# A change to a kernel

A Trainium2 kernel in raw Bass. Each change is traced through the code before it is run; then its result is given, and at the end why.

## The inputs

From the reference program:

~~~python
kernel_name = 'mk_early_fusion_d2_tok_img256_r4_02622d'
~~~

The reference program's inputs, by name, type and shape:

~~~text
x: float32 [8, 3, 64, 64]
txt: float32 [8, 77, 64]
L0_tok_ln1_g: float32 [192]
L0_tok_ln1_b: float32 [192]
L0_tok_W1: float32 [192, 64]
L0_tok_b1: float32 [64]
L0_tok_ln2_g: float32 [64]
L0_tok_ln2_b: float32 [64]
L0_tok_Wp1: float32 [64, 64]
L0_tok_bp1: float32 [64]
L0_tok_lnp_g: float32 [64]
L0_tok_lnp_b: float32 [64]
L0_tok_Wp2: float32 [64, 64]
L0_tok_bp2: float32 [64]
L0_attn_ln_g: float32 [64]
L0_attn_ln_b: float32 [64]
L0_attn_w_qkv: float32 [64, 768]
L0_attn_w_out: float32 [256, 64]
L0_attn_b_out: float32 [64]
L0_attn_res_kernel: float32 [8, 1, 33, 1]
L0_ffn_Wr: float32 [64, 8]
L0_ffn_br: float32 [8]
L0_ffn_ln_g: float32 [8, 64]
L0_ffn_ln_b: float32 [8, 64]
L0_ffn_W1: float32 [8, 64, 256]
L0_ffn_b1: float32 [8, 256]
L0_ffn_W2: float32 [8, 256, 64]
L0_ffn_b2: float32 [8, 64]
L1_attn_e: float32 [4, 512, 64]
L1_attn_p: float32 [512, 64]
L1_attn_ln_scale: float32 [64]
L1_attn_W_q: float32 [8, 64, 64]
L1_attn_W_k: float32 [8, 64, 64]
L1_attn_W_v: float32 [8, 64, 64]
L1_attn_W_o: float32 [64, 512]
L1_attn_gamma: float32 [1, 8, 1, 1]
L1_ffn_sW1: float32 [64, 64]
L1_ffn_sb1: float32 [64]
L1_ffn_sW2: float32 [64, 128]
L1_ffn_sb2: float32 [128]
L1_ffn_sW3: float32 [128, 64]
L1_ffn_sb3: float32 [64]
L1_ffn_eW1: float32 [4, 64, 128]
L1_ffn_eb1: float32 [4, 128]
L1_ffn_eW2: float32 [4, 128, 64]
L1_ffn_eb2: float32 [4, 64]
L1_ffn_eW3: float32 [4, 64, 64]
L1_ffn_eb3: float32 [4, 64]
L1_ffn_gW: float32 [64, 4]
L1_ffn_gb: float32 [4]
~~~

## The kernel

This version passes the check below. Parts that the changes do not touch are left out, as marked.

~~~python
import itertools
from contextlib import ExitStack
import numpy as np
import concourse.bass as bass
from concourse import mybir
F32 = mybir.dt.float32
F32R = mybir.dt.float32r
ALU = mybir.AluOpType
ACT = mybir.ActivationFunctionType
AX = mybir.AxisListType
B = 8
D = 64
NI = 64
NX = 77
COPIES = 3
N = COPIES * NI + NX
# ... lines 17 to 20 left out
NL = LM - ZL + 1
U = NI + NX + 1
UT = U // 2
BP = B // 2
KP = 96
UL = U + KP
H = 8
DH = 32
SC = DH ** -0.5
TAPS = 33
HALO = TAPS // 2
T0W = (COPIES - 1) * NI + UT + HALO
T1C = (COPIES - 1) * NI + UT - HALO
CW = 304
# ... lines 35 to 41 stand in the diff
E0 = 8
EH = 256
E1 = 4
ROOT = float(np.sqrt(ZL))
SIG = 11.0 / 16.0
N_S = -3.5 * SIG
S_D = 27.0 / 32.0
# ... lines 49 to 88 left out
W_P1, W_P2, W_QKV, W_S1, W_S2, W_E1, W_Q, W_K, W_VT, W_OT, W_F1 = (
    0, 64, 128, 1664, 1728, 1856, 2368, 2880, 3392, 3904, 4416)
W_W = 4416 + E0 * EH
QKV = 3 * H * DH
# ... lines 93 to 97 left out
def program(nc, xpatch, txt, w1, ln1, vec, mat, wide, const, taps, out):
    with ExitStack() as ctx:
        def sb(name, shape, dt=F32):
            return ctx.enter_context(nc.sbuf_tensor(name, shape, dt))
        sems = {}
        def sem(name):
            if name not in sems:
                sems[name] = nc.alloc_semaphore(name=name)
            return sems[name]
# ... lines 107 to 110 left out
        PS = ctx.enter_context(nc.psum_tensor("PS", [128, 8, 512], F32))
        CO = sb("CO", [128, C_W])
        VE = sb("VE", [128, V_W])
        MA = sb("MA", [128, W_Q])
        MF = sb("MF", [128, E0 * EH])
        MQ = sb("MQ", [128, 2 * H * D])
        HALVES = (slice(0, D), slice(D, 128))
        WI = sb("WI", [128, X_W])
        ident = CO[:, C_ID:C_ID + 128]
        NG = sb("NG", [128, H + 2])
        FB1 = sb("FB1", [128, 2 * E0])
        WU = sb("WU", [1, 3])
        ZK = sb("ZK", [128, 512], F32R)
        CD = sb("CD", [128, D])
        WV = sb("WV", [128, H * D])
        WQ = sb("WQ", [128, H * D])
        W2 = sb("W2", [128, 2, H, D])
# ... lines 128 to 135 stand in the diff
        def fs(name, shape, dt=F32):
            return first.enter_context(nc.sbuf_tensor(name, shape, dt))
        TP = fs("TP", [128, H, T0W + N - T1C])
        HU = fs("HU", [128, BP, U])
        XL = fs("XL", [128, BP, U])
        MV = fs("MV", [D, W_F1 - W_VT])
        HX = fs("HX", [128, BP, U])
        XAP = fs("XAP", [128, BP, UL])
        def spin(n, bank=7, low=0):
            for _ in range(n):
                if low:
                    nc.tensor.matmul(PS[low:128, bank, 0:256], ZK[:, 0:128 - low].bitcast(F32), ZK[:, 0:256].bitcast(F32),
                                     start=True, stop=True)
                else:
                    nc.tensor.matmul(PS[:, bank, :], ZK[:, 0:128], ZK[:, :], start=True, stop=True)
# ... lines 151 to 154 left out
        S = ExitStack()
        def ts(name, shape, dt=F32):
            return S.enter_context(nc.sbuf_tensor(name, shape, dt))
# ... lines 158 to 183 left out
        with nc.Block() as block:
            @block.sync
            def _(sp):
# ... lines 187 to 191 left out
                sp.dma_start(MA[:, 0:W_QKV], mat[:, 0:W_QKV]).then_inc(sem("token_mats"), 16)
                sp.dma_start(HU[:, :, NI:NI + NX], txt.rearrange("f (b n) -> f b n", b=BP)).then_inc(sem("text"), 16)
                sp.dma_start(MA[:, W_QKV:W_Q], mat[:, W_QKV:W_Q]).then_inc(sem("mats"), 16)
# ... lines 195 to 208 left out
            def _(act):
# ... lines 210 to 214 left out
                def centred(k, dst, src, rows):
                    act.wait_ge(sem("w_sum"), k + 1)
                    nc.scalar.mul(MN[0:rows, k:k + 1], MN[0:rows, k:k + 1], 1.0 / D).then_inc(sem("w_mean"), 1)
                    act.wait_ge(sem("w_mean"), k + 1)
                    nc.scalar.activation(dst[:, :], src, ACT.Identity, bias=MN[0:rows, k:k + 1]).then_inc(sem("w_cent"), 1)
# ... lines 220 to 222 left out
                nc.scalar.mul(V3[:, 1:2], VE[:, V_BA:V_BA + 1], (GRP - 1.0) / GRP).then_inc(sem("third"), 1)
                centred(0, WCA, W1A[:, :], 128)
                nc.scalar.mul(WGA[:, :], WCA[:, :], G1A[:, 0:1]).then_inc(sem("w_prep"), 1)
                centred(1, WCB, W1B[:, :], D)
                nc.scalar.mul(WGB[:, :], WCB[:, :], G1B[:, 0:1]).then_inc(sem("w_prep"), 1)
# ... lines 228 to 236 left out
                nc.scalar.copy(CB[:, 0:1], PS[:, 3, 0:1]).then_inc(sem("b1"), 1)
# ... lines 238 to 244 left out
                nc.scalar.mul(PG1[:, :], PC1[:, :], VE[:, V_G2:V_G2 + 1]).then_inc(sem("p1_prep"), 1)
                act.wait_ge(sem("bp1_mm"), 1)
                nc.scalar.copy(CB[:, 1:2], PS[:, 6, 0:1]).then_inc(sem("bp1"), 1)
# ... lines 248 to 258 left out
                for c in range(2):
                    act.wait_ge(sem("a_cent"), c + 1)
                    nc.scalar.activation(AQ[:, c, :], PS[:, 1 + c, 0:2 * U], ACT.Square).then_inc(sem("a_sq"), 1)
# ... lines 262 to 274 left out
                for c in range(2):
                    s = slice(2 * c, 2 * c + 2)
                    act.wait_ge(sem("a_norm"), c + 1)
                    nc.scalar.activation(XAP[:, s, 0:U - 1],
                                         A2[:, c, :].rearrange("p (b n) -> p b n", b=2)[:, :, 0:U - 1], ACT.Identity,
                                         scale=VE[:, V_GA:V_GA + 1], bias=VE[:, V_BA:V_BA + 1])
                    act.wait_ge(sem("a_pooled"), c + 1)
                    nc.scalar.activation(XAP[:, s, one + 1:one + 90], PL[:, s, 1:90], ACT.Identity, scale=V3[:, 0:1],
                                         bias=VE[:, V_BA:V_BA + 1])
                    nc.scalar.activation(XAP[:, s, one:one + 1], PL[:, s, 0:1], ACT.Identity, scale=V3[:, 0:1],
                                         bias=V3[:, 1:2])
                act.wait_ge(sem("wides"), 16)
                nc.scalar.mul(NG[:, :], WI[:, X_GAM:X_GAM + H + 2], -1.0)
            @block.gpsimd
            def _(pool):
# ... lines 290 to 296 stand in the diff
                pool.wait_ge(sem("text"), 16)
                pool.wait_ge(sem("stream"), 1)
                nc.gpsimd.tensor_scalar(HX[:, :, :], HU[:, :, :], VE[:, V_BO:V_BO + 1], None, ALU.add)
            @block.tensor
            def _(pe):
# ... lines 302 to 304 left out
                spin(8)
# ... lines 306 to 381 left out
            def _(dve):
                v = nc.vector
                dve.wait_ge(sem("w1_in"), 80)
                v.tensor_reduce(MN[:, 0:1], W1A[:, :], AX.X, ALU.add, negate=True).then_inc(sem("w_sum"), 1)
                v.tensor_reduce(MN[0:D, 1:2], W1B[:, :], AX.X, ALU.add, negate=True).then_inc(sem("w_sum"), 1)
                dve.wait_ge(sem("p_mean"), 1)
                v.tensor_tensor(XC0[:, :], XA0[:, :], PS[:, 0, :], ALU.subtract).then_inc(sem("p_cent"), 1)
                v.tensor_tensor(XC1[:, :], XA1[:, :], PS[0:D, 0, :], ALU.subtract).then_inc(sem("p_cent"), 1)
                dve.wait_ge(sem("token_mats"), 16)
                v.tensor_reduce(MN[:, 2:3], MA[:, W_P1:W_P1 + D], AX.X, ALU.add, negate=True).then_inc(sem("w_sum"), 1)
# ... lines 392 to 409 left out
                for c in range(2):
                    dve.wait_ge(sem("a_sq"), c + 1)
                    v.tensor_copy(AC[:, c, :], PS[:, 1 + c, 0:2 * U]).then_inc(sem("a_kept"), 1)
# ... lines 413 to 419 left out
                for c in range(2):
                    dve.wait_ge(sem("a_spread"), c + 1)
                    v.tensor_tensor(A2[:, c, :], AC[:, c, :], PS[:, 5 + c, 0:2 * U], ALU.mult).then_inc(sem("a_norm"), 1)
# ... lines 423 to 427 left out
                    v.tensor_reduce(PL[:, s, 21:22], a2[:, :, NI - 2:NI], AX.X, ALU.add).then_inc(sem("a_ends"), 1)
# ... lines 429 to 445 left out
        def within(name, rows, n):
            own = flat[0:rows, places[name] - sizes[name]:places[name]]
# ... lines 448 to 468 left out
        def logits(p, weights, n, bank=LOGITS):
# ... lines 470 to 494 left out
        def high_weights(p, n, bank):
            return nc.scalar.copy(WT[0:2 * n, p, :], PS[0:2 * n, bank, 0:NP])
        def low_weights(p, n, bank):
            return nc.vector.tensor_tensor(WT[32:32 + 2 * n, p, :], PS[0:2 * n, bank, 0:NP], WT[0:2 * n, p, :], ALU.subtract)
        def router_read(dve, tag, bias, n):
# ... lines 500 to 507 left out
            nc.vector.tensor_reduce(RM[:, 0, :], L, AX.X, ALU.max).then_inc(sem(tag + "_read"), 1)
# ... lines 509 to 511 left out
        def router_dve(dve, tag, n, gates):
# ... lines 513 to 534 left out
            if gates:
# ... lines 536 to 538 left out
                v.tensor_tensor(D_, T, wide(RM[:, 2, :]), ALU.subtract).then_inc(sem(tag + "_gsub"), 1)
# ... lines 540 to 617 left out
        S = ExitStack()
        QM = ts("QM", [128, 2, UL])
        KM = ts("KM", [128, 2, UL])
        VU = ts("VU", [128, 3, 2, H * DH])
        M3 = ts("M3", [NL, 2, 4])
        E3 = ts("E3", [NL, H, U])
        Z3 = ts("Z3", [NL, 4, H])
        P3 = ts("P3", [128, 2, H, NL])
        M1 = ts("M1", [UT, 4, 4])
        E1_ = ts("E1_", [UT, H, 2, NL])
        P1 = ts("P1", [UT, 2 * H, NL])
        Z1 = ts("Z1", [UT, 3, 2 * H])
        PT = ts("PT", [128, 2, H, U])
# ... lines 631 to 637 stand in the diff
        DD = ts("DD", [NL, 2, 4, NL])
        EE = ts("EE", [NL, 2, 2 * H, NL])
        MX = ts("MX", [NL, 4, 4])
# ... lines 641 to 660 stand in the diff
            return W_QKV + b % 2 * QKV
        def bank(b, x):
            return x + 4 if b == 0 else x
        def value_bank(b):
            return 3 if b else 5
        def quad(b, rows, width):
            return PS[0:rows, bank(b, 0):bank(b, 0) + 4, 0:width]
        with nc.Block() as block:
            @block.tensor
            def _(pe):
                def project(b):
                    if b > 1:
# ... lines 673 to 691 stand in the diff
                        pe.wait_ge(sem("f_pt"), 2)
                    pe.wait_ge(sem("f_q"), upto(b, 1, 1))
                    pe.wait_ge(sem("f_k"), upto(b, 1, 1))
# ... lines 695 to 697 left out
                    for hh in range(2):
                        for r in range(4):
                            rows = slice(32 * r, 32 * r + 32)
                            last = nc.tensor.matmul(PS[0:NL, bank(b, r), hh * U:(hh + 1) * U], QM[rows, hh, U:U + NL],
                                                    KM[rows, hh, 0:U], start=True, stop=True)
# ... lines 703 to 726 left out
                def weigh(b):
                    pe.wait_ge(sem("f_p3"), upto(b, 2, 2))
                    for hh in range(2):
                        for t in range(2):
                            for r in range(4):
                                h = 4 * hh + r
                                last = nc.tensor.matmul(PS[32 * r:32 * r + 32, bank(b, 0), hh * NL:(hh + 1) * NL],
                                                        VU[:, b % 3, t, h * DH:(h + 1) * DH], P3[:, t, h, :],
                                                        start=t == 0, stop=t == 1, skip_group_check=True)
                    last.then_inc(sem("f_wt"), 1)
                def turn_weighed(b):
                    pe.wait_ge(sem("f_wx"), upto(b, 1, 1))
                    for hh in range(2):
                        last = nc.tensor.transpose(PS[0:NL, bank(b, 1), hh * 128:(hh + 1) * 128], WX[:, hh, :], ident)
                    last.then_inc(sem("f_w"), 1)
# ... lines 742 to 753 stand in the diff
                            e = 2 * g + half
                            last = nc.tensor.matmul(PS[32 * g:32 * g + 32, TAIL, half * EH:(half + 1) * EH],
                                                    VE[0:D, V_FB + e:V_FB + e + 1].broadcast_to([D, 32]),
                                                    MF[0:D, e * EH:(e + 1) * EH], start=True, stop=True, skip_group_check=True)
                    last.then_inc(sem("fb1_mm"), 1)
                def ffn_bias_turned():
                    pe.wait_ge(sem("fb1_row"), 1)
                    for k in range(4):
                        last = nc.tensor.matmul(PS[:, TAIL, 4 * k:4 * k + 4], rows[:, k * 128:(k + 1) * 128], ident[:, 0:128:32],
                                                start=True, stop=True)
                    last.then_inc(sem("fb1_col"), 1)
                def value_out():
                    for h in range(H):
                        for o in range(2):
                            last = nc.tensor.matmul(PS[o * D:(o + 1) * D, TAIL + 1, h * D:(h + 1) * D],
# ... lines 769 to 774 stand in the diff
                        pe.wait_ge(sem("fb1"), 1)
# ... lines 776 to 789 stand in the diff
                            pe.wait_ge(sem("f_st"), upto(b, STEPS, 2 * it - 1 + q))
                        else:
                            pe.wait_ge(sem("f_y0"), upto(b, 2, q + 1))
# ... lines 793 to 801 stand in the diff
                        pe.wait_ge(sem("f_u"), upto(b, 1, 1))
                        pe.wait_ge(sem("f_pt"), upto(b, 2, 2))
# ... lines 804 to 808 left out
                    for c, h in heads:
                        nc.tensor.matmul(PS[c:c + 32, TAIL + hh, 0:COPIES * NI], UU[:, b % 2, h, :],
                                         PT[:, b % 2, h, 0:NI].unsqueeze(1).broadcast_to([128, COPIES, NI]),
                                         start=True, stop=False, skip_group_check=True)
# ... lines 813 to 833 left out
                def centred():
                    pe.wait_ge(sem("f_pt"), upto(B - 1, 2, 2))
# ... lines 836 to 911 left out
                def scores(p):
# ... lines 913 to 916 left out
                    for g in range(4):
                        o, hh = divmod(g, 2)
                        for r in range(4):
                            rows = slice(32 * r, 32 * r + 32)
# ... lines 921 to 923 left out
                def sums(i):
                    pe.wait_ge(sem("n_a"), i + 1)
                    for h in range(H):
                        c = i * H + h
                        last = nc.tensor.matmul(PS[KP:128, SUMS, c // DH * NL:(c // DH + 1) * NL],
# ... lines 929 to 934 stand in the diff
                scores(0)
                proj(1, 1)
# ... lines 937 to 943 left out
                spin(2, SCORES, 96)
# ... lines 945 to 953 left out
                spin(2, SCORES, 96)
# ... lines 955 to 960 left out
                weigh(0)
                sums(7)
# ... lines 963 to 969 stand in the diff
                attend(B - 1, 0)
                attend(B - 1, 1)
                pe.wait_ge(sem("d_step"), 1)
                spin(2, NORMS)
                out_proj(B - 1)
                spin(4, NORMS)
# ... lines 976 to 978 left out
                pe.wait_ge(sem("d_squared"), BP)
                variances(BP - 1, 1, KT * (BP - 1)).then_inc(sem("d_var"), 1)
# ... lines 981 to 986 stand in the diff
                                  ).then_inc(sem("f_q"), 1)
                def exps3(b, first=0, end=H):
                    act.wait_ge(sem("f_m3"), upto(b, 1, 1))
                    for h in range(first, end):
                        r, hh = h % 4, h // 4
                        last = nc.scalar.activation(E3[:, h, :], PS[0:NL, bank(b, r), hh * U:(hh + 1) * U], ACT.Exp,
# ... lines 993 to 995 left out
                def exps1(b, k):
# ... lines 997 to 1001 left out
                    for r in (2 * k, 2 * k + 1):
                        for hh in range(2):
                            for t in range(2):
                                h, c = 4 * hh + r, (2 * hh + t) * NL
                                last = nc.scalar.activation(E1_[:, h, t, :], PS[0:UT, r, c:c + NL], ACT.Exp,
# ... lines 1007 to 1009 left out
                def turned3(b):
                    for t in range(2):
                        act.wait_ge(sem("f_t3"), upto(b, 2, t + 1))
                        src = PS[0:UT, bank(b, 2 * t):bank(b, 2 * t) + 2, 0:4 * NL]
                        dst = P3[0:UT, t, :, :].rearrange("p (k g) n -> p k (g n)", k=2)
                        nc.scalar.mul(dst, src, CO[0:UT, C_KW + t:C_KW + t + 1]).then_inc(sem("f_p3"), 1)
# ... lines 1016 to 1023 stand in the diff
                        act.wait_ge(sem("f_out"), upto(b - 1, 1, 1))
                    nc.scalar.copy(OC[:, :, :], PS[:, TAIL:TAIL + 2, 0:N]).then_inc(sem("f_oo"), 1)
                def weighed(b):
                    act.wait_ge(sem("f_wt"), upto(b, 1, 1))
                    nc.scalar.copy(WX[:, :, :], PS[:, bank(b, 0), 0:2 * NL].rearrange("p (k n) -> p k n", k=2)
# ... lines 1029 to 1033 left out
                def prepared(e):
                    if e == 0:
                        act.wait_ge(sem("fb1_mm"), 1)
                    if e == 10:
                        act.wait_ge(sem("wvo_mm"), 1)
                        nc.scalar.copy(WV[:, :], PS[:, TAIL + 1, :]).then_inc(sem("wvo"), 1)
                    elif e < E0:
                        own = slice(e * EH, (e + 1) * EH)
                        nc.scalar.mul(MF[:, own], MF[:, own], VE[:, V_FG + e:V_FG + e + 1])
                    elif e == 8:
                        nc.scalar.copy(SEL[:, :], CO[:, C_SEL:C_SEL + E0 * D])
                    else:
                        nc.scalar.mul(CD[:, :], CO[:, C_DROP:C_DROP + D], VE[:, V_LS:V_LS + 1]).then_inc(sem("cd"), 1)
                def opened(b):
                    if b > 1:
# ... lines 1049 to 1063 stand in the diff
                            else:
# ... lines 1065 to 1071 stand in the diff
                        if b == 0 and it == 0:
                            exps1(0, 1)
                        for k in (2 * it, 2 * it + 1):
                            for piece in PREPARED.get(k, ()) if b == 0 else ():
                                prepared(piece)
                            if b and k == 4:
# ... lines 1078 to 1083 stand in the diff
                            if b == B - 1:
                                for work in NORM.get(k, ()):
                                    work()
# ... lines 1087 to 1103 left out
                def weights_kept(k):
# ... lines 1105 to 1107 left out
                    else:
                        dst = (WR_[:, :, :, :].rearrange("p w h d -> p (w h d)"), W2[:, 0, :, :].rearrange("p h d -> p (h d)"),
# ... lines 1110 to 1115 left out
                def copied(p, part):
# ... lines 1117 to 1120 left out
                    dst = QL[:, p % 3, 2 * part:2 * part + 2, :, :]
                    if part:
                        nc.scalar.copy(dst, src).then_inc(sem("n_qk"), 1)
                    else:
                        nc.scalar.mul(dst, src, SC).then_inc(sem("n_qk"), 1)
# ... lines 1126 to 1158 left out
                act.wait_ge(sem("n_pad"), PADS)
# ... lines 1160 to 1162 left out
                act.wait_ge(sem("n_rck"), 1)
# ... lines 1164 to 1172 left out
            def _(pool):
                def normal1(b):
                    pool.wait_ge(sem("f_z1"), upto(b, 2, 2))
                    pool.wait_ge(sem("f_e10"), upto(b, 1, 1))
                    if b:
                        pool.wait_ge(sem("f_t1"), upto(b - 1, 2, 2))
# ... lines 1179 to 1194 stand in the diff
                    p, own = i // 2, slice(i % 2 * H, (i % 2 + 1) * H)
                    pool.wait_ge(sem("n_zr"), p + 1)
                    pool.wait_ge(sem("n_e0"), p + 1)
                    nc.gpsimd.tensor_tensor(AA[0:NL, i, :, 0:NL], EE[:, p % 2, own, :],
                                            ZR[:, p % 2, own].unsqueeze(2).broadcast_to([NL, H, NL]),
# ... lines 1200 to 1202 left out
                nc.gpsimd.memset(VU[D:128, :, :, :], 0.0).then_inc(sem("n_pad"), 1)
                pool.wait_ge(sem("n_pad"), 1)
                nc.gpsimd.memset(SL[:, :], 0.0).then_inc(sem("n_slide"), 1)
# ... lines 1206 to 1212 stand in the diff
                    pool.wait_ge(sem("n_pad"), k + 2)
                for i in range(B):
# ... lines 1215 to 1218 left out
            def _(dve):
                v = nc.vector
                def key(b):
                    dve.wait_ge(sem("f_pk"), upto(b, 1, 1))
                    v.tensor_copy(KM[:, :, :], PS[:, bank(b, 2), 0:2 * UL].rearrange("p (j n) -> p j n", j=2)
                                  ).then_inc(sem("f_k"), 1)
                def value(b):
                    dve.wait_ge(sem("f_v"), upto(b, 1, 1))
# ... lines 1227 to 1235 left out
                def top1(b):
                    dve.wait_ge(sem("f_s1"), upto(b, 1, 1))
                    for k in range(2):
                        own = slice(2 * k, 2 * k + 2)
                        v.tensor_reduce(M1[:, own, :], PS[0:UT, own, 0:4 * NL].rearrange("p r (g n) -> p r g n", g=4), AX.X,
                                        ALU.max, negate=True).then_inc(sem("f_m1x"), 1)
                def total3(b):
                    dve.wait_ge(sem("f_e3"), upto(b, 1, 1))
                    v.tensor_reduce(Z3[:, 0, :], E3[:, :, 0:NI], AX.X, ALU.add).then_inc(sem("f_z3"), 1)
# ... lines 1245 to 1266 left out
                def small(b):
                    dve.wait_ge(sem("f_w"), upto(b, 1, 1))
                    dve.wait_ge(sem("f_r3"), upto(b, 1, 1))
                    v.tensor_tensor(AA[0:NL, b, :, SMALL], PS[0:NL, bank(b, 1), 0:H * DH].rearrange("p (g n) -> p g n", g=H),
                                    Z3[:, 2, :].unsqueeze(2).broadcast_to([NL, H, DH]), ALU.mult).then_inc(sem("f_w0"), 1)
                def residual(b):
                    own = HX[HALVES[b % 2], b // 2, :]
# ... lines 1274 to 1306 left out
                        normalised(p, p).then_inc(sem("d_done"), 1)
                NORM = {2: (kept_early,), 7: (inverted,), 10: (ranked_first,),
# ... lines 1309 to 1322 stand in the diff
                                        inverse1(b + 1)
# ... lines 1324 to 1331 stand in the diff
                            if b == 0 and k == 3:
                                dve.wait_ge(sem("fb1_mm"), 1)
                                v.tensor_copy(rows, PS[:, TAIL, :]).then_inc(sem("fb1_row"), 1)
                            if b == 0 and k == 5:
                                dve.wait_ge(sem("fb1_col"), 1)
                                v.tensor_tensor(FB1[:, :].rearrange("p (g k) -> p g k", k=4),
                                                PS[:, TAIL, 0:2 * E0].rearrange("p (k g) -> p g k", g=4),
# ... lines 1339 to 1352 left out
                def shifted(i):
                    dve.wait_ge(sem("n_score"), i + 1)
                    v.tensor_reduce(MX[:, :, :], score, AX.X, ALU.max, negate=True).then_inc(sem("n_max"), 1)
# ... lines 1356 to 1392 left out
                sums = PS[KP:128, SUMS, 0:B * H // DH * NL].rearrange("p (g n) -> p g n", n=NL)
                dve.wait_ge(sem("n_sums"), B)
                v.tensor_reduce(CX[:, 0:1], sums[:, :, 1:NL], AX.XY, ALU.max).then_inc(sem("n_top"), 1)
                v.tensor_reduce(CX[:, 1:2], sums[:, :, 0], AX.X, ALU.max).then_inc(sem("n_top"), 1)
                dve.wait_ge(sem("n_top"), 2)
                v.scalar_tensor_tensor(out=CX[:, 2:3], in0=CX[:, 1:2], scalar=1.0 / ROOT, in1=CX[:, 0:1],
                                       op0=ALU.mult, op1=ALU.max).then_inc(sem("n_top"), 1)
                dve.wait_ge(sem("n_top"), 3)
# ... lines 1401 to 1407 stand in the diff
                v.tensor_scalar(RCK[:, :], RC[:, :], SIG, None, ALU.mult).then_inc(sem("n_rck"), 1)
                for b in range(B):
# ... lines 1410 to 1415 left out
        WT = sb("WT", [128, BP, NP], F32R)
        WG = sb("WG", [128, BP, NP])
# ... lines 1418 to 1422 left out
        S = ExitStack()
        PAIRS = E0 // 2
        STEPS, LAG, HOLD = BP * PAIRS, 2, 4
# ... lines 1426 to 1464 left out
        with nc.Block() as block:
            @block.tensor
            def _(pe):
# ... lines 1468 to 1569 left out
                def scores(b, m):
# ... lines 1571 to 1574 left out
                    for t in range(2 if m < LAST else 1):
# ... lines 1576 to 1581 left out
                        else:
                            for j in range(2):
                                for r, c in diagonal:
                                    last = nc.tensor.matmul(PS[HALVES[c], 1 + r, 0:NP], ZT[HALVES[r], b, 32 - 32 * j:96 - 32 * j],
                                                            PR[HALVES[r], b % 2, 2 * c + j, :], start=j == 0, stop=j == 1,
                                                            skip_group_check=True)
                        last.then_inc(sem("d_s"), 1)
                def weigh(b, m):
# ... lines 1590 to 1594 left out
                    for k in range(2 if m < LAST else 1):
                        need(pe, ("d_e", 10 * b + 2 * m + (k + 1 if m < LAST else 2)))
                        h = (m + 4 * k) * D
                        for r, t in diagonal:
                            last = nc.tensor.matmul(PS[HALVES[t], ACC[r], 0:NP],
                                                    VM[HALVES[r], b % 2, t, h:h + D] if m < LAST else VR[HALVES[r], b % 2, t, :],
                                                    EX[HALVES[r], n, k, t, :], start=m == k == 0, stop=m == LAST,
                                                    skip_group_check=True)
# ... lines 1603 to 1692 left out
            def _(act):
# ... lines 1694 to 1717 left out
                def values(n):
                    need(act, ("d_v", n + 1), ("d_pv", UNITS * (n - 1)))
                    nc.scalar.copy(VM[:, n % 2, :, :], PS[:, MADE:MADE + 2, :]).then_inc(sem("d_vm"), 1)
# ... lines 1721 to 1755 left out
                for s in range(STEPS):
# ... lines 1757 to 1768 left out
                    if s == LAG - 1:
                        for p in range(BP):
                            need(act, ("r_turned", p + 1), ("clear", 2))
                            nc.scalar.copy(WG[0:E0, p, :], PS[0:E0, 4 + p, 0:NP]).then_inc(sem("r_high"), 1)
# ... lines 1773 to 1789 left out
                own, other = HALVES[(B - 1) % 2], HALVES[B % 2]
                nc.scalar.copy(RU[own, :], RS[other, :]).then_inc(sem("d_turn"), 1)
            @block.vector
            def _(dve):
# ... lines 1794 to 1911 left out
                v.tensor_tensor(mine, RS[HALVES[o], :], mine, ALU.add).then_inc(sem("d_own"), 1)
                need(dve, ("d_own", B), ("d_turn", B))
                v.tensor_tensor(mine, RU[HALVES[o], :], mine, ALU.add).then_inc(sem("d_res"), 1)
            @block.gpsimd
            def _(pool):
# ... lines 1917 to 1925 left out
                def residual(b):
                    i, o = divmod(b, 2)
                    mine, own, other = HT[HALVES[o], i, 0:N], HALVES[o], HALVES[1 - o]
                    need(pool, ("d_acc", b + 1))
                    nc.gpsimd.tensor_tensor(mine, RS[own, :], mine, ALU.add).then_inc(sem("d_own"), 1)
                    pool.wait_ge(sem("d_own"), b + 1)
                    nc.gpsimd.tensor_copy(RU[own, :], RS[other, :]).then_inc(sem("d_turn"), 1)
                    pool.wait_ge(sem("d_turn"), b + 1)
                    nc.gpsimd.tensor_tensor(mine, RU[own, :], mine, ALU.add).then_inc(sem("d_res"), 1)
# ... lines 1935 to 1963 left out
        S = ExitStack()
# ... lines 1965 to 1983 left out
        for use in ORDER:
# ... lines 1985 to 1992 left out
        with nc.Block() as block:
# ... lines 1994 to 2127 left out
            def _(act):
# ... lines 2129 to 2142 left out
                def gate(p, q):
# ... lines 2144 to 2147 left out
                    nc.scalar.copy(GB[:, p % 2, q, :, :], PS[:, bank:bank + 2, 0:NP]).then_inc(sem("g_act"), 1)
# ... lines 2149 to 2184 left out
                for k in range(2):
                    need(act, filled("turn", k))
                    for m in range(2):
                        high_weights(2 * k + m, E1, banks("turn", k) + m).then_inc(sem("k_high"), 1)
# ... lines 2189 to 2302 left out
~~~

## The check

Each version is built for the chip and then run in the instruction-level simulator with its race detector on. The run must end, and the outputs must be finite and agree with the reference within bounds. A version can fail by a data race, a semaphore race, a deadlock, NaN or inf, wrong values, a read of memory that it has not written, or a refusal by the build. The simulator fills memory that was never written with NaN and refuses most reads of bytes that still belong to an earlier tile.

## Change 1, to the kernel above

~~~diff
--- before.py
+++ after.py
@@ -35,7 +35,9 @@
 NP = 270
 TT = 90
 NT = 3
-SW = NL + DH
+NW = 96
+SW = NW + DH
+TURNS = [[(j, (j + m) % 4) for j in range(4)] for m in range(4)]
 ITERS = 6
 EPS = 1e-5
 PF = 192
@@ -128,8 +130,10 @@
         WR_ = sb("WTURN", [128, 2, H // 2, D])
         MM = sb("MM", [128, H // 2 * D])
         SEL = sb("SEL", [128, E0 * D], F32R)
-        RC = sb("RC", [NL, 1])
-        RCK = sb("RCK", [NL, 1])
+        WQH = sb("WQH", [128, QKV], F32R)
+        WQL = sb("WQL", [128, QKV], F32R)
+        RC = sb("RC", [128, 1])
+        RCK = sb("RCK", [128, 1])
         HT = sb("HT", [128, B // 2, NP])
         AA = sb("AA", [128, B, H, SW])
         first = ExitStack()
@@ -290,7 +294,7 @@
                 nc.gpsimd.memset(ZK[:, :].bitcast(F32), 0.0).then_inc(sem("idle_tile"), 1)
                 pool.wait_ge(sem("idle_tile"), 1)
                 for k, pad in enumerate((HU[:, :, U - 1:U], XAP[:, :, U - 1:U + 1], XAP[:, :, U + NL:UL], HT[:, :, N:NP],
-                                         AA[D:128, :, :, :])):
+                                         AA[:, :, :, :])):
                     nc.gpsimd.memset(pad, 0.0).then_inc(sem("zeroed"), 1)
                     pool.wait_ge(sem("zeroed"), k + 1)
                 pool.wait_ge(sem("w1_in"), 80)
@@ -631,7 +635,7 @@
         ST = ts("ST", [128, 2, H, SW])
         NN = ts("NN", [128, H, SW])
         STD = ts("STD", [128, 3 * 8 * KP])
-        SA, TD = (STD[0:NL, k * H * SW:(k + 1) * H * SW].rearrange("p (h n) -> p h n", h=H) for k in range(2))
+        SA, TD = (STD[:, k * H * SW:(k + 1) * H * SW].rearrange("p (h n) -> p h n", h=H) for k in range(2))
         UU = ts("UU", [128, 2, H, DH])
         OC = ts("OC", [128, 2, N])
         QL = STD[:, :].rearrange("p (s j b n) -> p s j b n", s=3, j=4, b=2)
@@ -641,20 +645,21 @@
         ZZ = ts("ZZ", [NL, 2, 3, 2 * H])
         ZR = ts("ZR", [NL, 2, 2 * H])
         CX = ts("CX", [DH, 3])
-        CT = ts("CT", [NL, 1])
+        CT = ts("CT", [128, 1])
         CG = ts("CG", [DH, DH])
-        ON = ts("ON", [DH, NL])
+        ON = ts("ON", [DH, 128])
         SL = ts("SL", [NL, 2 * DH - 1])
         WX = ts("WX", [128, 2, NL])
+        XS = ts("XS", [128, UL], F32R)
         SCORES, PROJ, PINV, TAIL = 0, (4, 7), 4, 6
         rows = HU[:, :, :].rearrange("p b n -> p (b n)")[:, 0:2 * EH]
         SUMS, TOPS = 3, 4
         NORMS = 3
-        PADS = 6
+        PADS = 2
         STEPS = 2 * ITERS
         heads4 = lambda x: x.rearrange("p (g n) -> p g n", g=4)
         by_row = lambda x: x.rearrange("p (k r) n -> p r k n", k=2)
-        SMALL = slice(NL, SW)
+        SMALL = slice(NW, SW)
         def upto(b, n, k):
             return b * n + k
         def qkv(b):
@@ -673,19 +678,30 @@
                         pe.wait_ge(sem("f_pt"), upto(b - 1, 2, 2))
                     elif b:
                         pe.wait_ge(sem("f_e1"), 2)
+                    if b > 1:
+                        pe.wait_ge(sem("f_xl"), b - 1)
                     for j in range(4):
-                        last = nc.tensor.matmul(PS[:, bank(b, 1 + j // 2), (j % 2) * UL:(j % 2 + 1) * UL],
-                                                MA[:, qkv(b) + j * 128:qkv(b) + (j + 1) * 128], XAP[:, b // 2, :],
-                                                start=True, stop=True)
+                        dst = PS[:, bank(b, 1 + j // 2), (j % 2) * UL:(j % 2 + 1) * UL]
+                        if b > 1:
+                            nc.tensor.matmul(dst, WQH[:, j * 128:(j + 1) * 128], XS[:, :], start=True, stop=False)
+                            last = nc.tensor.matmul(dst, WQL[:, j * 128:(j + 1) * 128], XS[:, :], start=False, stop=True)
+                        else:
+                            last = nc.tensor.matmul(dst, MA[:, qkv(b) + j * 128:qkv(b) + (j + 1) * 128], XAP[:, b // 2, :],
+                                                    start=True, stop=True)
                         if j % 2:
                             last.then_inc(sem("f_pk" if j == 3 else "f_pq"), 1)
                 def values(b):
                     if b == 0:
                         pe.wait_ge(sem("f_q"), 1)
                     for t in range(2):
-                        last = nc.tensor.matmul(PS[0:UT, value_bank(b), t * 256:(t + 1) * 256],
-                                                XAP[:, b // 2, t * UT:(t + 1) * UT],
-                                                MA[:, qkv(b) + 512:qkv(b) + 768], start=True, stop=True)
+                        dst = PS[0:UT, value_bank(b), t * 256:(t + 1) * 256]
+                        if b > 1:
+                            x = XS[:, t * UT:(t + 1) * UT]
+                            nc.tensor.matmul(dst, x, WQH[:, 512:768], start=True, stop=False)
+                            last = nc.tensor.matmul(dst, x, WQL[:, 512:768], start=False, stop=True)
+                        else:
+                            last = nc.tensor.matmul(dst, XAP[:, b // 2, t * UT:(t + 1) * UT],
+                                                    MA[:, qkv(b) + 512:qkv(b) + 768], start=True, stop=True)
                     last.then_inc(sem("f_v"), 1)
                 def scores3(b):
                     if b == 1:
@@ -742,12 +758,17 @@
                 def turn1(b):
                     pe.wait_ge(sem("f_p1"), upto(b, 1, 1))
                     pe.wait_ge(sem("f_w0"), upto(b, 1, 1))
-                    for h in range(H):
+                    for q in range(2):
                         for t in range(2):
-                            c = h % 2 * U + t * UT
-                            last = nc.tensor.transpose(PS[0:NL, h // 2, c:c + UT], P1[:, 2 * h + t, :], ident[0:UT, 0:UT])
-                        if h % 4 == 3:
-                            last.then_inc(sem("f_t1"), 1)
+                            for m in range(3):
+                                w = min(32, NL - 32 * m)
+                                for k, g in TURNS[m]:
+                                    h = 4 * q + k
+                                    c = h % 2 * U + t * UT
+                                    last = nc.tensor.matmul(PS[32 * g:32 * g + w, h // 2, c:c + UT],
+                                                            P1[:, 2 * h + t, 32 * m:32 * m + w], ident[0:UT, 0:UT],
+                                                            start=True, stop=True, skip_group_check=True)
+                        last.then_inc(sem("f_t1"), 1)
                 def ffn_bias():
                     for half in range(2):
                         for g in range(4):
@@ -769,6 +790,11 @@
                                                     MV[:, M_VT + h * D:M_VT + (h + 1) * D],
                                                     MV[:, M_OT + h * D:M_OT + (h + 1) * D], start=True, stop=True)
                     last.then_inc(sem("wvo_mm"), 1)
+                def blanks(bank):
+                    for k, g in TURNS[3]:
+                        nc.tensor.matmul(PS[32 * g:32 * g + 32, bank, k * SW:(k + 1) * SW], ZK[:, 0:32].bitcast(F32),
+                                         ZK[:, 0:SW].bitcast(F32),
+                                         start=True, stop=True)
                 def start(b):
                     pe.wait_ge(sem("f_w0"), upto(b, 1, 1))
                     if b == 1:
@@ -776,14 +802,20 @@
                         pe.wait_ge(sem("wvo"), 1)
                     if b > 1:
                         pe.wait_ge(sem("f_res"), upto(b - 2, 3, 3))
+                    if b == 0:
+                        blanks(PINV)
+                        blanks(PINV + 1)
                     for q in range(2):
-                        for h in range(4 * q, 4 * q + 4):
-                            last = nc.tensor.matmul(PS[0:NL, TAIL + q, h % 4 * SW:(h % 4 + 1) * SW],
-                                                    AA[:, b, h, 0:NL], AA[:, b, h, :], start=True, stop=True)
+                        blanks(TAIL + q)
+                        for m in range(3):
+                            for k, g in TURNS[m]:
+                                last = nc.tensor.matmul(PS[32 * g:32 * g + 32, TAIL + q, k * SW:(k + 1) * SW],
+                                                        AA[:, b, 4 * q + k, 32 * m:32 * m + 32], AA[:, b, 4 * q + k, :],
+                                                        start=True, stop=True)
                         last.then_inc(sem("f_m0"), 1)
                 def step(b, it, n):
                     for q in range(2):
-                        c0 = NL if n and it == ITERS - 1 else 0
+                        c0 = NW if n and it == ITERS - 1 else 0
                         if n:
                             pe.wait_ge(sem("f_n"), upto(b, STEPS, 2 * it + q + 1))
                         elif it:
@@ -793,9 +825,11 @@
                             if b:
                                 pe.wait_ge(sem("f_st"), upto(b - 1, STEPS, STEPS - 1 + q))
                         x = NN if n else ST[:, b % 2, :, :]
-                        for h in range(4 * q, 4 * q + 4):
-                            last = nc.tensor.matmul(PS[0:NL, PINV + q, h % 4 * SW + c0:(h % 4 + 1) * SW],
-                                                    x[:, h, 0:NL], x[:, h, c0:SW], start=True, stop=True)
+                        for m in range(3):
+                            for k, g in TURNS[m]:
+                                h = 4 * q + k
+                                last = nc.tensor.matmul(PS[32 * g:32 * g + 32, PINV + q, k * SW + c0:(k + 1) * SW],
+                                                        x[:, h, 32 * m:32 * m + 32], x[:, h, c0:SW], start=True, stop=True)
                         last.then_inc(sem("f_m2" if n else "f_m1"), 1)
                 def attend(b, hh):
                     if hh == 0:
@@ -929,6 +963,8 @@
                                                 SL[:, DH - 1 - c % DH:2 * DH - 1 - c % DH], AA[0:NL, i, h, 0:NL],
                                                 start=c == 0, stop=c == B * H - 1, skip_group_check=True)
                     last.then_inc(sem("n_sums"), 1)
+                for k in range(4):
+                    spin(1, k)
                 proj(0, 0)
                 proj(0, 1)
                 proj(1, 0)
@@ -963,7 +999,7 @@
                 turn_weighed(0)
                 pe.wait_ge(sem("n_diag"), 1)
                 pe.wait_ge(sem("n_ones"), 1)
-                nc.tensor.matmul(PS[0:NL, TOPS, 0:DH], ON[:, :], CG[:, :], start=True, stop=True).then_inc(sem("n_tops"), 1)
+                nc.tensor.matmul(PS[:, TOPS, 0:DH], ON[:, :], CG[:, :], start=True, stop=True).then_inc(sem("n_tops"), 1)
                 start(0)
                 for b in range(B):
                     body(b)
@@ -981,6 +1017,10 @@
                 spin(6, NORMS)
             @block.scalar
             def _(act):
+                def high(b):
+                    if b > 2:
+                        act.wait_ge(sem("f_v"), upto(b - 1, 1, 1))
+                    nc.scalar.copy(XS[HALVES[b % 2], :], XAP[HALVES[b % 2], b // 2, :]).then_inc(sem("f_xh"), 1)
                 def query(b):
                     act.wait_ge(sem("f_pq"), upto(b, 1, 1))
                     nc.scalar.mul(QM[:, :, :], PS[:, bank(b, 1), 0:2 * UL].rearrange("p (j n) -> p j n", j=2), SC
@@ -1016,8 +1056,8 @@
                 def turned1(b):
                     for s in range(2):
                         act.wait_ge(sem("f_t1"), upto(b, 2, s + 1))
-                        nc.scalar.copy(PT[0:NL, b % 2, 4 * s:4 * s + 4, :].rearrange("p (k g) n -> p k (g n)", k=2),
-                                       PS[0:NL, 2 * s:2 * s + 2, 0:2 * U]).then_inc(sem("f_pt"), 1)
+                        nc.scalar.copy(PT[:, b % 2, 4 * s:4 * s + 4, :].rearrange("p (k g) n -> p k (g n)", k=2),
+                                       PS[:, 2 * s:2 * s + 2, 0:2 * U]).then_inc(sem("f_pt"), 1)
                 def attended(b):
                     act.wait_ge(sem("f_o"), upto(b, 2, 2))
                     if b:
@@ -1049,15 +1089,15 @@
                         act.wait_ge(sem("f_u"), upto(b - 2, 1, 1))
                     for q in range(2):
                         act.wait_ge(sem("f_m0"), upto(b, 2, q + 1))
-                        both = heads4(PS[0:NL, TAIL + q, 0:4 * SW])
-                        nc.scalar.mul(ST[0:NL, b % 2, 4 * q:4 * q + 4, 0:NL], both[:, :, 0:NL], RCK[:, 0:1])
-                        nc.scalar.copy(ST[0:NL, b % 2, 4 * q:4 * q + 4, SMALL], both[:, :, SMALL]).then_inc(sem("f_y0"), 1)
+                        both = heads4(PS[:, TAIL + q, 0:4 * SW])
+                        nc.scalar.mul(ST[:, b % 2, 4 * q:4 * q + 4, 0:NW], both[:, :, 0:NW], RCK[:, 0:1])
+                        nc.scalar.copy(ST[:, b % 2, 4 * q:4 * q + 4, SMALL], both[:, :, SMALL]).then_inc(sem("f_y0"), 1)
                 def closed(b):
                     act.wait_ge(sem("f_st"), upto(b, STEPS, STEPS))
-                    nc.scalar.mul(UU[0:NL, b % 2, :, :], ST[0:NL, b % 2, :, SMALL], RC[:, 0:1]).then_inc(sem("f_u"), 1)
+                    nc.scalar.mul(UU[:, b % 2, :, :], ST[:, b % 2, :, SMALL], RC[:, 0:1]).then_inc(sem("f_u"), 1)
                 def body(b):
                     for it in range(ITERS):
-                        c0 = NL if it == ITERS - 1 else 0
+                        c0 = NW if it == ITERS - 1 else 0
                         for q in range(2):
                             if it:
                                 act.wait_ge(sem("f_st"), upto(b, STEPS, 2 * it - 1 + q))
@@ -1065,7 +1105,7 @@
                                 act.wait_ge(sem("f_y0"), upto(b, 2, q + 1))
                                 if b:
                                     act.wait_ge(sem("f_td"), upto(b - 1, STEPS, STEPS - 1 + q))
-                            nc.scalar.mul(SA[:, 4 * q:4 * q + 4, c0:SW], ST[0:NL, b % 2, 4 * q:4 * q + 4, c0:SW], S_D
+                            nc.scalar.mul(SA[:, 4 * q:4 * q + 4, c0:SW], ST[:, b % 2, 4 * q:4 * q + 4, c0:SW], S_D
                                           ).then_inc(sem("f_sa"), 1)
                         if b and it == 0:
                             closed(b - 1)
@@ -1078,6 +1118,8 @@
                                 attended(b - 1)
                             if b == 0 and k == 3:
                                 turned1(0)
+                            if k == 5 and b + 2 < B:
+                                high(b + 2)
                             front = FRONT if b else FIRST
                             if b + 1 < B and k in front:
                                 front[k](b + 1)
@@ -1179,16 +1221,37 @@
                     nc.gpsimd.tensor_tensor(P1[:, :, :], E1_[:, :, :, :].rearrange("p h t n -> p (h t) n"),
                                             Z1[:, 2, :].unsqueeze(2).broadcast_to([UT, 2 * H, NL]),
                                             ALU.mult).then_inc(sem("f_p1"), 1)
+                def own_weights(o):
+                    return MA[HALVES[o], W_QKV + o * QKV:W_QKV + (o + 1) * QKV]
+                def high_weights(o):
+                    nc.gpsimd.tensor_copy(WQH[HALVES[o], :], own_weights(o)).then_inc(sem("f_wh"), 1)
+                    pool.wait_ge(sem("f_wh"), o + 1)
+                def low_weights(o):
+                    nc.gpsimd.tensor_tensor(WQL[HALVES[o], :], own_weights(o), WQH[HALVES[o], :], ALU.subtract).then_inc(sem("f_wl"), 1)
+                    pool.wait_ge(sem("f_wl"), o + 1)
+                def low(b):
+                    own, other = HALVES[b % 2], HALVES[1 - b % 2]
+                    pool.wait_ge(sem("f_xh"), b - 1)
+                    nc.gpsimd.tensor_tensor(XS[other, :], XAP[own, b // 2, :], XS[own, :], ALU.subtract).then_inc(sem("f_xl"), 1)
+                    pool.wait_ge(sem("f_xl"), b - 1)
                 def body(b):
                     for it in range(ITERS):
-                        c0 = NL if it == ITERS - 1 else 0
+                        c0 = NW if it == ITERS - 1 else 0
                         for q in range(2):
                             pool.wait_ge(sem("f_sa"), upto(b, STEPS, 2 * it + q + 1))
                             pool.wait_ge(sem("f_n"), upto(b, STEPS, 2 * it + q + 1))
                             nc.gpsimd.tensor_tensor(TD[:, 4 * q:4 * q + 4, c0:SW], SA[:, 4 * q:4 * q + 4, c0:SW],
-                                                    NN[0:NL, 4 * q:4 * q + 4, c0:SW], ALU.subtract).then_inc(sem("f_td"), 1)
+                                                    NN[:, 4 * q:4 * q + 4, c0:SW], ALU.subtract).then_inc(sem("f_td"), 1)
                         if b == 0 and it == 0:
                             normal1(0)
+                        if it in (1, 2, 3, 5) and b + 2 < B:
+                            pool.wait_ge(sem("f_td"), upto(b, STEPS, 2 * it + 2))
+                        if b == 0 and it in (1, 2):
+                            high_weights(it - 1)
+                        if b == 0 and it in (3, 5):
+                            low_weights(it // 4)
+                        if b + 2 < B and it == (5 if b == 0 else 3):
+                            low(b + 2)
                         if b + 1 < B and it == 4:
                             normal1(b + 1)
                 def normalised(i):
@@ -1206,7 +1269,7 @@
                 pool.wait_ge(sem("n_slide"), 1)
                 nc.gpsimd.tensor_copy(SL[:, DH - 1:DH], CO[0:NL, C_DV:C_DV + 1]).then_inc(sem("n_slide"), 1)
                 nc.gpsimd.memset(ON[:, :], 1.0).then_inc(sem("n_ones"), 1)
-                pads = [P3[D:128, :, :, :], ST[D:128, :, :, :], NN[D:128, :, :], PT[D:128, :, :, :], UU[D:128, :, :, :]]
+                pads = [P3[D:128, :, :, :]]
                 pool.wait_ge(sem("n_slide"), 2)
                 for k, pad in enumerate(pads):
                     nc.gpsimd.memset(pad, 0.0).then_inc(sem("n_pad"), 1)
@@ -1309,14 +1372,14 @@
                         11: (rescaled, lambda: ranked(dve, "d", EARLY, NORMS, 1))}
                 def body(b):
                     for it in range(ITERS):
-                        c0 = NL if it == ITERS - 1 else 0
+                        c0 = NW if it == ITERS - 1 else 0
                         for n in range(2):
                             for q in range(2):
                                 own = slice(4 * q, 4 * q + 4)
                                 if n == 0:
                                     dve.wait_ge(sem("f_m1"), upto(b, STEPS, 2 * it + q + 1))
-                                    v.scalar_tensor_tensor(out=NN[0:NL, own, :], in0=ST[0:NL, b % 2, own, :], scalar=N_S,
-                                                           in1=heads4(PS[0:NL, PINV + q, 0:4 * SW]),
+                                    v.scalar_tensor_tensor(out=NN[:, own, :], in0=ST[:, b % 2, own, :], scalar=N_S,
+                                                           in1=heads4(PS[:, PINV + q, 0:4 * SW]),
                                                            op0=ALU.mult, op1=ALU.add).then_inc(sem("f_n"), 1)
                                     if b and b + 1 < B and it == 4 and q == 0:
                                         total1(b + 1)
@@ -1324,8 +1387,8 @@
                                 else:
                                     dve.wait_ge(sem("f_m2"), upto(b, STEPS, 2 * it + q + 1))
                                     dve.wait_ge(sem("f_td"), upto(b, STEPS, 2 * it + q + 1))
-                                    v.scalar_tensor_tensor(out=ST[0:NL, b % 2, own, c0:SW],
-                                                           in0=heads4(PS[0:NL, PINV + q, 0:4 * SW])[:, :, c0:SW],
+                                    v.scalar_tensor_tensor(out=ST[:, b % 2, own, c0:SW],
+                                                           in0=heads4(PS[:, PINV + q, 0:4 * SW])[:, :, c0:SW],
                                                            scalar=S_M, in1=TD[:, own, c0:SW],
                                                            op0=ALU.mult, op1=ALU.add).then_inc(sem("f_st"), 1)
                             k = 2 * it + n
@@ -1401,7 +1464,7 @@
                 v.tensor_scalar(CG[:, :], ident[0:DH, 0:DH], CX[:, 2:3], None, ALU.mult).then_inc(sem("n_diag"), 1)
                 small(0)
                 dve.wait_ge(sem("n_tops"), 1)
-                v.tensor_reduce(CT[:, :], PS[0:NL, TOPS, 0:DH], AX.X, ALU.max).then_inc(sem("n_top"), 1)
+                v.tensor_reduce(CT[:, :], PS[:, TOPS, 0:DH], AX.X, ALU.max).then_inc(sem("n_top"), 1)
                 dve.wait_ge(sem("n_top"), 4)
                 v.reciprocal(RC[:, :], CT[:, :]).then_inc(sem("n_rc"), 1)
                 dve.wait_ge(sem("n_rc"), 1)
~~~

### Trace

**Step 1. Hunks in order.**
- Constants: NW = 96, SW = NW + DH = 128, and TURNS, a table of (head, quadrant) pairs.
- WQH, WQL [128, 768] F32R are added; RC and RCK grow to 128 rows.
- The first block's memset covers all of AA.
- SA and TD take 128 rows; CT, ON grow; XS [128, UL] F32R is added; PADS goes from 6 to 2; SMALL starts at NW.
- `project`, `values`: for b > 1 two F32R matmuls with WQH, WQL and XS; new wait on f_xl.
- `turn1`: matmuls into quadrants of banks 0..3 instead of transposes.
- `blanks` is new; `start` and `step` write 32-row quadrants in banks 6, 7 and 4, 5.
- Four spins on banks 0..3 open the tensor queue; the TOPS matmul (bank 4) writes 128 rows.
- Scalar: `high`, full-height `turned1`, `opened`, `closed`, `body`.
- Pool: `high_weights`, `low_weights`, `low`, extra f_td waits, a single pad.
- Vector: full-height NN, ST and CT.

**Step 2. Sizes.** Four heads at SW = 128 make 512 fp32, exactly one 2 KiB PSUM bank. SA plus TD need 2·8·128 = 2048 floats against STD's 3·8·96 = 2304. `pads` now has one entry and VU's memset raises n_pad once, so n_pad reaches 2 = PADS. SBUF grows by about 9 KiB per partition, mostly WQH and WQL; the total cannot be formed because several allocations are left out.

**Step 3. Is the rotation consistent?** Row block m of head k lands in quadrant (k+m)%4. For k = 0 the blocks 0, 1, 2 land in quadrants 0, 1, 2 and quadrant 3 is blank; for k = 3 they land in 3, 0, 1 and quadrant 2 is blank. `step` multiplies x[:, h] by itself over 128 partitions, so a row permutation common to both operands cancels, and the output is placed by the same table. NN combines ST and PSUM in the same rotation. `start` reads the unrotated AA and writes rotated rows. PT uses the same table with h = 4q + k as UU does, so `attend` agrees.

**Step 4. Do the unwritten rows hold valid data?** AA columns NL..95 and rows past NL are zeroed by the full memset, since normal writes cover only 0:NL and SMALL. Their products are zero. Blank quadrants of TAIL+q are refilled in every `start`. Blank quadrants of banks 4 and 5 are filled once at b = 0, and for b ≥ 1 `bank(b, x)` stays at 0..3, with `value_bank` 3. In `turned1` all 128 rows of banks 0..3 are read; the opening `spin(1, k)` writes every row, and later stale scores meet zero rows of UU. No unwritten read appears here.

**Step 5. Split projections.** WQH holds the same-layout weights of each parity in its own half, and XS holds the high part in one half and the low remainder in the other, so the contraction gives both parts. `high(2)` runs at b = 0, k = 5, raising f_xh to 1; `low(2)` waits f_xh ≥ 1 after `low_weights(1)` has waited f_wl ≥ 2; it raises f_xl to 1, and `project(2)` waits f_xl ≥ 1. For b = 3, `high` waits f_v ≥ 3, so the reads of XS for b = 2 have ended. For b = 7, `low` runs in body 5 and raises f_xl to 6, which `project(7)` awaits. These hold. Pool writes no PSUM.

**Step 6. Bank 4 around `start(0)`.** The tensor queue reads:
`nc.tensor.matmul(PS[:, TOPS, 0:DH], ON[:, :], CG[:, :], ...).then_inc(sem("n_tops"), 1)`
followed directly by `start(0)`. TOPS = 4 and PINV = 4, so the two share a bank. For b = 0 `start` waits only
`pe.wait_ge(sem("f_w0"), upto(b, 1, 1))`, that is f_w0 ≥ 1; the b == 1 and b > 1 waits are skipped. Then `blanks(PINV)` writes bank 4.

The vector queue reads: `small(0)`, which raises f_w0 to 1; `dve.wait_ge(sem("n_tops"), 1)`; then
`v.tensor_reduce(CT[:, :], PS[:, TOPS, 0:DH], AX.X, ALU.max).then_inc(sem("n_top"), 1)`.

Is the reduce ordered before the blanks? f_w0 comes from `small(0)`, which stands ahead of the reduce. n_tops orders the reduce after the matmul, not the blanks after the reduce. The n_diag and n_ones waits are older still. No printed wait between matmul and blanks concerns n_top, n_rc or n_rck.

**Step 7. Do the bytes overlap?** TURNS[3] begins with (0, 3), so the first blank writes PS[96:128, 4, 0:128]. The reduce reads PS[0:128, 4, 0:32]. Partitions 96..127, columns 0..31 are in both. The remaining blanks (k = 1, 2, 3) touch other columns but the same bank and quadrants 0, 1, 2, which the reduce also reads. The Trainium skill's page "PSUM — Partial Sum Buffer" states that TensorE writing and VectorE reading one bank and quadrant at once is a collision and must be guarded by a semaphore per bank and quadrant.

**Step 8. Was it protected before?** The first write of bank 4 after TOPS used to be in `step(0, 0, 0)`, behind f_y0. f_y0 comes from `opened`, which uses RCK, and the scalar queue waits n_rck, raised after RC, itself after the CT reduce. The old `start` wrote only banks 6 and 7. Moving a bank 4 write ahead of f_y0 drops that chain. Bank 5's blanks are different: its reader is `small(0)`, which f_w0 does cover.

**Step 9. Other places.** `turn1` keeps two f_t1 increments, after heads 0..3 (banks 0, 1) and 4..7 (banks 2, 3), so `turned1` matches. Quadrant starts 0, 32, 64, 96 are already used by `weigh`. The low part's output on the other half of the partitions is a form that the later `residual` also uses on Pool. No build refusal is visible.

**Step 10. Weighing.** The unordered pair in steps 6 and 7 exists on every schedule: a read of bank 4 by VectorE and an overwrite by TensorE, with overlapping bytes. If the zeros landed first, the maximum in rows 96..127 would be zero and its reciprocal inf, but the missing order should be met first. The forecast is a data race on PSUM bank 4.

Verdict before the run: it fails with a data race (chance of passing: 6 in 100).

### Result

The version failed with a data race.

~~~text
PsumBankConflict: PSUM bank conflict (core 0): DVE READ(PS) and the earlier PE WRITE(PS) both use PSUM bank 4, partitions 0-31, and nothing orders them: the earlier instruction is PE instruction #354 and engine DVE is only synchronized with PE instructions through #352.
Prior Instruction I-684 :  PE Matmult out=[dt.float32@PS_set+2176:[[4096, 32], [1, 128]]] in=[dt.float32@ZK_set:[[512, 128], [1, 128]], dt.float32@ZK_set:[[512, 128], [1, 32]]] start_tensor_calc=True stop_tensor_calc=True tile_size=(128, 32) tile_position=(0, 0) 
Current Instruction I-6095 : DVE TensorReduce wait:S[n_tops]>=1 out=[dt.float32@CT_set:[[1, 128], [1, 1]]] in=[dt.float32@PS_set+2048:[[4096, 128], [1, 32]]] op=AluOpType.max axis=AxisListType.X  update:S[n_top]++1
~~~

## Trying a fix

Step 6 found it. PE #354, at PS+2176, is likely the k = 1 blank: bank 4, partitions 0-31, columns 128..255. The CT reduce, waiting only n_tops, shares its bank and quadrant. The b = 0 blanks must wait until that reduce raises n_top to 4.

~~~diff
--- before.py
+++ after.py
@@ -804,4 +804,5 @@
                         pe.wait_ge(sem("f_res"), upto(b - 2, 3, 3))
                     if b == 0:
+                        pe.wait_ge(sem("n_top"), 4)
                         blanks(PINV)
                         blanks(PINV + 1)
~~~

The two maxima, the combined value and the CT reduce raise n_top to 4, so the count is reached only after bank 4 has been read. The TOPS matmul precedes the new wait on the tensor queue, so no cycle arises. Bank 5 is covered by f_w0. The remaining risk is a second fault in the rewritten projections, quadrant turns or left-out schedules, which the first stop hid. Chance of passing: 79 in 100.

The patched version passed the check.

The run confirms that a wait for `n_top` ≥ 4 orders the CT reduce ahead of both `blanks` calls; the patched version was not run on a chip. The patch cures the fault and keeps the whole change. It gives up one overlap: at b = 0 the bank 6 and 7 matmuls of `start` now also wait for the reduce. The run shows no second fault, and the printed code shows no other place to mend.

## Why change 1 failed

Two engines on one PSUM bank and quadrant need an order between them even where their columns differ, by the message and the Trainium skill's page "PSUM — Partial Sum Buffer". By that page an overlap on the chip raises PSUM_COLLISION, and the colliding reads mostly return wrong data. Before the change, the first write of bank 4 after the reduce stood in `step`, behind `f_y0`, and so behind RCK and the reduce.

The trace in hindsight. Steps 6 and 7 decided it, and step 8 rightly found the lost protection. The message names the second blank, which step 7 listed among those on other columns of the same bank. The pass of the patched version settles, for the simulator, the build and space doubts of steps 2 and 9 and the read and ordering doubts of steps 4 and 5, since apart from the added wait it keeps that code. The growth of about 9 KiB in step 2 rests on NL, whose definition is partly left out.

To carry over. When a change adds or moves up a write to a PSUM bank, find the earlier accesses by other engines to the same bank and quadrants, under every name that the bank has. Check that the new write is ordered after them, directly or through a chain of waits; a count raised by an earlier step of the reader's queue does not cover the read.
